# A change to a kernel

A Trainium2 kernel in raw Bass. Each change is traced through the code before it is run; then its result is given, and at the end why.

## The inputs

The reference program's inputs, by name, type and shape:

~~~text
L0_attn_x: float32 [2, 1024, 128]
L0_attn_Wq: float32 [128, 128]
L0_attn_bq: float32 [128]
L0_attn_Wk: float32 [128, 128]
L0_attn_bk: float32 [128]
L0_attn_Wv: float32 [128, 128]
L0_attn_bv: float32 [128]
L0_attn_Wm: float32 [128, 128]
L0_attn_bm: float32 [128]
L0_ffn_Wg: float32 [16, 128]
L0_ffn_We_gate: float32 [16, 64, 128]
L0_ffn_We_up: float32 [16, 64, 128]
L0_ffn_We_down: float32 [16, 128, 64]
L0_ffn_Ws_gate: float32 [256, 128]
L0_ffn_Ws_up: float32 [256, 128]
L0_ffn_Ws_down: float32 [128, 256]
L0_ffn_Wsg: float32 [1, 128]
~~~

## The kernel

This version passes the check below. Parts that the changes do not touch are left out, as marked.

~~~python
import concourse.bass as bass
from concourse import mybir
from contextlib import ExitStack
F32 = mybir.dt.float32
F32R = mybir.dt.float32r
BF16 = mybir.dt.bfloat16
U32 = mybir.dt.uint32
ALU = mybir.AluOpType
ACT = mybir.ActivationFunctionType
AX = mybir.AxisListType
P = 128
D = 128
B, S = 2, 1024
T = B * S
NT = T // P
CH = 512
TC = CH // P
NCH = T // CH
E, MH, SH = 16, 64, 256
EH = E * MH + SH
NF = EH // P
NR = E + 1
H, HS = 16, 8
SCALE = HS ** -0.5
NQ = 4
HQ = H // NQ
TB = S // P
CB = S // CH
ROWS = 9 * HS
SHIFT = ROWS
VC = HS + 1
EPS = 1e-5
BIG = -1e30
HALF0 = [(0, h, i, 0) for i in range(TC) for h in range(HQ)]
HALF1 = [(1, h, i, p) for i in range(TC) for h in range(HQ) for p in range(2)]
OLD = 5
TURNS = HALF0[:OLD] + ["max1"] + HALF0[OLD:] + HALF1[:2] + ["max0"] + HALF1[2:]
NTURN = len(TURNS)
UNITS = [(cc, j) for cc in range(CB) for j in range(TC * (cc + 1))]
NU = len(UNITS)
NN = B * NQ
def unit_shape(cc, j):
    q0 = max(CH * cc, P * j)
    return q0, CH * (cc + 1) - q0, P * j >= CH * cc
def turn_no(N, k):
    if N == NN:
        return NN * NTURN - 1
    return N * NTURN + k - (1 if N or k > OLD else 0)
def turns_at():
    def cost(turn):
        half, h, i, piece = (0, 0, 0, 0) if isinstance(turn, str) else turn
        return 150 + (CH if half > piece else (i + 1) * P)
# ... lines 53 to 65 left out
TURNS_AT = turns_at()
EARLY = TURNS.index(HALF0[-1]) + 1
NPB = 3
G_BANK, U_BANKS, C_BANKS, Y_BANK, FRONT_BANK, SIDE_BANK = 0, (1, 2), (3, 4), 5, 6, 7
O_BANK, A_BANKS, ST_BANKS = 0, (1, 2, 3, 4), (5, 6, 7)
FRONT_BANK2 = 3
EARLY_KS = [k for k in range(EARLY) if k != OLD]
EARLY_TURNS = len(EARLY_KS)
def bank_of(a):
    return FRONT_BANK if a < EARLY_TURNS else A_BANKS[a % len(A_BANKS)]
def macaron(nc, x_in, w_gate, w_up, w_down, w_route, Wq, bq, Wk, bk, Wv, bv, Wm, bm, out):
    ctx = ExitStack()
    with ctx:
        def sb(name, shape, dt=F32):
            return ctx.enter_context(nc.sbuf_tensor(name, shape, dt))
        def sem(name):
            return ctx.enter_context(nc.semaphore(name))
# ... lines 83 to 149 left out
        qf = [v[:, 0:2 * CH].rearrange("p (s t) -> p s t", s=2) for v in spare]
        qr = [v[:, 2 * CH:4 * CH].rearrange("p (s t) -> p s t", s=2) for v in spare]
        qp = [v[:, 4 * CH:7 * CH].bitcast(BF16).rearrange("p (s a t) -> p s a t", s=2, a=3) for v in spare]
        ps = ctx.enter_context(nc.psum_tensor("ps", [P, 8, CH], F32))
        parts = nc.dram_tensor("parts", [B, CB, NQ, 2, 3, HS, HQ, CH], BF16, kind="Internal").ap()
# ... lines 155 to 170 left out
        vstep = sem("vstep")
        out_stored = sem("out_stored")
        FFN_SEMS = ("ve_ready", "pow_done", "xn_ready", "xT_psum", "xTh_ready", "xTl_ready", "lgT_psum", "lgT_ready",
# ... lines 174 to 182 left out
        qf_ready, part0_ready = sem("qf_ready"), sem("part0_ready")
        rest_ready = sem("rest_ready")
        part1_ready, part2_ready = sem("part1_ready"), sem("part2_ready")
        v_ready = sem("v_ready")
        parts_stored = sem("parts_stored")
# ... lines 188 to 191 left out
        o_ready = sem("o_ready")
        ot_psum, at_done = sem("ot_psum"), sem("at_done")
        atT_psum, atT_ready = sem("atT_psum"), sem("atT_ready")
        mo_psum, xa_added = sem("mo_psum"), sem("xa_added")
        blk = ctx.enter_context(nc.Block())
        def ge(eng, s, v):
            if v > 0:
                eng.wait_ge(s, v)
        def xs(c):
            return x[:, c * TC:(c + 1) * TC, :]
# ... lines 202 to 220 left out
            def store_parts(k):
                sp.wait_ge(part2_ready, k + 1)
                for n in range(NQ):
                    sp.dma_start(parts[k // CB, k % CB, n, :, :, :, :, :].rearrange("s a d h t -> (d h) (s a) t"),
                                 qp[k % 2][n * HQ * HS:(n + 1) * HQ * HS, :, :, :].rearrange("p s a t -> p (s a) t"))\
                        .then_inc(parts_stored, 16)
            def load_stack(b, n, chunks):
                for c in chunks:
                    def stacked(w, a0, a1):
                        return parts[b, c, n, w, a0:a1, :, :, :].rearrange("a d h t -> (a d) (h t)")
                    sp.dma_start(Ks[0:ROWS, n, c, :, :].rearrange("r h t -> r (h t)"),
                                 stacked(1, 0, 3).unsqueeze(0).broadcast_to([3, 3 * HS, HQ * CH])).then_inc(stack_loaded[n], 16)
                    for a in range(3):
                        sp.dma_start(Qs[a * 3 * HS:(a + 1) * 3 * HS, n, c, :, :].rearrange("r h t -> r (h t)"),
                                     stacked(0, a, a + 1).unsqueeze(0).broadcast_to([3, HS, HQ * CH])).then_inc(stack_loaded[n], 16)
                    if b and c == 0:
                        sp.dma_start(Qs[SHIFT:SHIFT + 2, n, :, :, :].rearrange("a c h t -> a (c h) t"),
                                     pads[0:2, 0, :].unsqueeze(1).broadcast_to([2, CB * HQ, CH])).then_inc(stack_loaded[n], 16)
            def load_shift(N, half):
                sp.wait_ge(a_done, (turn_no(N, TURNS.index("max0")) if half == 0 else turn_no(N + 1, OLD)) + 1)
                for part in range(2):
                    sp.dma_start(Qs[SHIFT + part:SHIFT + part + 1, N % NQ, half, :, :].rearrange("a h t -> a (h t)"),
                                 srow[:, half, part, :]).then_inc(shift_loaded[half], 16)
# ... lines 244 to 264 left out
                sp.wait_ge(ffn_sems[1]["y_added"], c + 1)
# ... lines 266 to 268 left out
        def _(pool):
            done = [0]
            def step(ins):
                done[0] += 1
                ins.then_inc(const_step, 1)
                pool.wait_ge(const_step, done[0])
            def inv_sqrt(k, ready, done, n):
                pool.wait_ge(ready, n + 1)
                pool.tensor_tensor(rstd[:, k, :], ve[:, k, :], neg_half[:], ALU.pow).then_inc(done, 1)
            def front(s, c):
                inv_sqrt(0, s["ve_ready"], s["pow_done"], c)
            def side(c):
                inv_sqrt(1, ve2_ready, pow2_done, c)
# ... lines 282 to 290 left out
            pool.memset(pads[:, 0, :], 0.0)
            pool.memset(pads[:, 1, :], 1.0).then_inc(pads_done, 1)
            step(pool.memset(sel[:], 0.0))
            routed = sel[:, 0:E * MH // P, :].rearrange("r f (s m) -> r f s m", m=MH)
            shared = sel[:, E * MH // P:NF, :]
            for part in range(3):
                pool.affine_select(out=routed, in_=routed, compare_op=ALU.not_equal, fill=1.0, base=-NR * part,
                                   pattern=[[-P // MH, E * MH // P], [-1, P // MH], [0, MH]], channel_multiplier=1)
                step(pool.affine_select(out=shared, in_=shared, compare_op=ALU.not_equal, fill=1.0,
                                        base=-NR * part - E, pattern=[[0, SH // P], [0, P]], channel_multiplier=1))
            pool.memset(ones_row[:], 1.0).then_inc(sel_done, 1)
            pool.wait_ge(high_parts, 4)
            pool.tensor_tensor(wdl[:], wd_in, wdh[:].bitcast(F32), ALU.subtract).then_inc(wdl_ready, 1)
            def low_h(s, g):
                if g < 0:
                    return
                pool.wait_ge(s["hh_ready"], g + 1)
                pool.tensor_tensor(hl[:, g % 2, :], hid_h[:, g % 2, :], hh[:, g % 2, :].bitcast(F32), ALU.subtract)\
                    .then_inc(s["hl_ready"], 1)
            for c in range(NCH):
                for f in range(NF):
                    low_h(s, c * NF + f - 2)
                    if f == 0 and c + 1 < NCH:
                        front(s, c + 1)
                    if c and f == 5:
                        side(c - 1)
                    if c == 0 and f == 3:
                        pool.memset(Vs[:], 1.0).then_inc(vpads_done, 1)
                    if c == 0 and f == 6:
                        step(pool.memset(mask[:], 0.0))
                        last = mask[:, CH - P:CH]
                        pool.affine_select(out=last, in_=last, compare_op=ALU.is_ge, fill=BIG, base=0,
                                           pattern=[[-1, P]], channel_multiplier=1).then_inc(mask_done, 1)
            low_h(s, NCH * NF - 2)
            low_h(s, NCH * NF - 1)
            side(NCH - 1)
            for U in range(NN * NU):
                cc, j = UNITS[U % NU]
                if unit_shape(cc, j)[2]:
                    pool.wait_ge(exp_done, (U + 1) * HQ)
                    v = pr[:, U % NPB, :, 0:P]
                    pool.affine_select(out=v, in_=v, compare_op=ALU.is_ge, fill=0.0, base=0,
# ... lines 333 to 344 left out
        def _(act):
            class Ffn:
                def __init__(self, s):
                    self.s = s
                def silu(self, c, f):
                    s, g = self.s, c * NF + f
                    act.wait_ge(s["g_psum"], g + 1)
                    ge(act, s["su_done"], g - 1)
                    act.activation(sg[:, f % 2, :], ps[:, G_BANK, :], ACT.Silu).then_inc(s["sg_ready"], 1)
                def evac_xT(self, c, bank=FRONT_BANK):
                    act.wait_ge(self.s["xT_psum"], c + 1)
                    act.activation(xTh[:, c % 2, :], ps[:, bank, :], ACT.Copy).then_inc(self.s["xTh_ready"], 1)
                def evac_lgT(self, c, bank=FRONT_BANK):
                    act.wait_ge(self.s["lgT_psum"], c + 1)
                    act.activation(lgT[:], ps[0:NR, bank, :], ACT.Copy).then_inc(self.s["lgT_ready"], 1)
                def tanh(self, c):
                    act.wait_ge(self.s["dz_ready"], c + 1)
                    act.activation(th[:], dz[:], ACT.Tanh, scale=0.5).then_inc(self.s["th_ready"], 1)
                def evac_cT(self, c, bank=FRONT_BANK):
                    act.wait_ge(self.s["cT_psum"], c + 1)
                    act.activation(cT[:, c % 2, :], ps[0:3 * NR, bank, 0:CH // 2].bitcast(BF16), ACT.Copy)\
                        .then_inc(self.s["cT_ready"], 1)
                def high_h(self, g):
                    if g < 0:
                        return
                    act.wait_ge(self.s["h_ready"], g + 1)
                    ge(act, self.s["h_used"], g - 1)
                    act.activation(hh[:, g % 2, :], hid_h[:, g % 2, :], ACT.Copy).then_inc(self.s["hh_ready"], 1)
                def evac_y(self, c):
                    act.wait_ge(self.s["h_used"], (c + 1) * NF)
                    ge(act, self.s["yb_psum"], c)
                    act.activation(yT, ps[:, Y_BANK, :], ACT.Copy).then_inc(self.s["yT_ready"], 1)
                def run(self, before):
                    for c in range(NCH):
                        for f in range(NF):
                            if c and f == 0:
                                self.evac_cT(c)
                            if c and f == 3:
                                self.evac_y(c - 1)
                            if c + 1 < NCH:
                                if f == 3:
                                    self.evac_xT(c + 1)
                                if f == 5:
                                    self.evac_lgT(c + 1)
                            before(c, f)
                            if c or f:
                                self.silu(c, f)
                            self.high_h(c * NF + f - 2)
                            if f == 7 and c + 1 < NCH:
                                self.tanh(c + 1)
                    self.high_h(NCH * NF - 2)
                    self.high_h(NCH * NF - 1)
                    self.evac_y(NCH - 1)
            def evac_xTa(k, bank=SIDE_BANK):
                act.wait_ge(xTa_psum, k + 1)
                ge(act, v_psum, k)
                act.activation(xTa[:], ps[:, bank, :], ACT.Copy).then_inc(xTa_ready, 1)
            def evac_qk(k, s):
                act.wait_ge(qk_psum, 2 * k + s + 1)
                ge(act, part2_ready, k)
                ge(act, parts_stored, k * NQ * 16)
                bias, scale = (bqs[:, 0:1], SCALE) if s == 0 else (bqk[:, 1:2], 1.0)
                act.activation(qf[k % 2][:, s, :], ps[:, SIDE_BANK, :], ACT.Identity, bias=bias, scale=scale).then_inc(qf_ready, 1)
                act.wait_ge(qf_ready, 2 * k + s + 1)
                act.activation(qp[k % 2][:, s, 0, :], qf[k % 2][:, s, :], ACT.Copy).then_inc(part0_ready, 1)
            def part1(k):
                act.wait_ge(rest_ready, k + 1)
                act.activation(qp[k % 2][:, :, 1, :], qr[k % 2], ACT.Copy).then_inc(part1_ready, 1)
            def side0(c, f):
                if f == 9 and c >= 1:
                    evac_xTa(c - 1)
                if c >= 2:
                    if f == 0:
                        evac_qk(c - 2, 0)
                    if f == 1:
                        evac_qk(c - 2, 1)
                    if f == 3:
                        part1(c - 2)
            def evac_o(K):
                N, cc = K // 2, K % 2
                act.wait_ge(pv_done, N * NU + (TC if cc == 0 else NU))
                if K == 0:
                    act.wait_ge(parts_stored, NCH * NQ * 16)
                act.activation(oT[:, N // NQ, N % NQ, cc * CH:(cc + 1) * CH], ps[:, O_BANK, :], ACT.Copy)\
                    .then_inc(o_ready, 1)
            def evac_atT(k, bank):
                act.wait_ge(atT_psum, k + 1)
                ge(act, mo_psum, k)
                act.activation(atT[:], ps[:, bank, :], ACT.Copy).then_inc(atT_ready, 1)
            def side1(c, f):
                if f == 7 and c < CB:
                    evac_atT(CB + c, SIDE_BANK)
            def high(w, src, loaded):
                act.wait_ge(loaded, 16)
                act.activation(w, src, ACT.Copy).then_inc(high_parts, 1)
# ... lines 440 to 449 left out
            act.wait_ge(attn_w_loaded, 8 * 16)
            act.mul(bqs[:], bqk[:, 0:1], SCALE).then_inc(bqs_ready, 1)
            act.wait_ge(bqs_ready, 1)
            first.run(side0)
            evac_qk(NCH - 2, 0)
            evac_qk(NCH - 2, 1)
            part1(NCH - 2)
            evac_xTa(NCH - 1, FRONT_BANK)
            evac_qk(NCH - 1, 0)
            evac_qk(NCH - 1, 1)
            part1(NCH - 1)
            second = Ffn(ffn_sems[1])
            for U in range(NN * NU):
                N, u = U // NU, U % NU
# ... lines 464 to 483 left out
            evac_o(2 * NN - 1)
            second.silu(0, 0)
            second.evac_cT(0, FRONT_BANK2)
            second.run(side1)
        @blk.tensor
        def _(pe):
            class Ffn:
                def __init__(self, s):
                    self.s = s
                def product(self, dst, high, low, c):
                    pe.matmul(dst, high, xTh[:, c % 2, :], start=True, stop=False)
                    pe.matmul(dst, high, xTl[:, c % 2, :], start=False, stop=False)
                    return pe.matmul(dst, low, xTh[:, c % 2, :], start=False, stop=True)
                def turn_x(self, c, bank=FRONT_BANK):
                    pe.wait_ge(self.s["xn_ready"], c + 1)
                    for t in range(TC):
                        ins = pe.transpose(ps[:, bank, t * P:(t + 1) * P], xn[:, 0, t, :], ident[:])
                    ins.then_inc(self.s["xT_psum"], 1)
                def logits(self, c, bank=FRONT_BANK):
                    pe.wait_ge(self.s["xTl_ready"], c + 1)
                    self.product(ps[0:NR, bank, :], wrh[:], wrl[:], c).then_inc(self.s["lgT_psum"], 1)
                def turn_logits(self, c, bank=FRONT_BANK):
                    pe.wait_ge(self.s["lgT_ready"], c + 1)
                    for t in range(TC):
                        ins = pe.transpose(ps[:, bank, t * NR:(t + 1) * NR], lgT[:, t * P:(t + 1) * P], ident[0:NR, 0:NR])
                    ins.then_inc(self.s["lg_psum"], 1)
                def turn_weights(self, c, bank=FRONT_BANK):
                    pe.wait_ge(self.s["cp_ready"], c + 1)
                    for t in range(TC):
                        ins = pe.transpose(ps[0:3 * NR, bank, 0:CH // 2].bitcast(BF16)[:, t * P:(t + 1) * P],
                                           cp[:, t, :, :].rearrange("p a r -> p (a r)"), identb[:])
                    ins.then_inc(self.s["cT_psum"], 1)
                def up(self, c, f):
                    s, g = self.s, c * NF + f
                    ge(pe, s["sg_ready"], g)
                    self.product(ps[:, G_BANK, :], wgh[:, f, :], wgl[:, f, :], c).then_inc(s["g_psum"], 1)
                    ge(pe, s["su_done"], g - 1)
                    self.product(ps[:, U_BANKS[f % 2], :], wuh[:, f, :], wul[:, f, :], c).then_inc(s["u_psum"], 1)
                def weights(self, c, f):
                    s, g = self.s, c * NF + f
                    if f == 0:
                        pe.wait_ge(s["cT_ready"], c + 1)
                    ge(pe, s["h_ready"], g - 1)
                    pe.matmul(ps[:, C_BANKS[f % 2], :], sel[:, f, :], cT[:, c % 2, :], start=True, stop=True)\
                        .then_inc(s["c_psum"], 1)
                def down(self, g):
                    if g < 0:
                        return
                    c, f = divmod(g, NF)
                    if g == 0:
                        pe.wait_ge(wdl_ready, 1)
                    pe.wait_ge(self.s["hh_ready"], g + 1)
                    if f == 0:
                        ge(pe, self.s["yT_ready"], c)
                    y, high = ps[:, Y_BANK, :], hh[:, f % 2, :]
                    pe.matmul(y, wdh[:, f, :], high, start=f == 0, stop=False)
                    pe.matmul(y, wdl[:, f, :], high, start=False, stop=False)
                    pe.wait_ge(self.s["hl_ready"], g + 1)
                    pe.matmul(y, wdh[:, f, :], hl[:, f % 2, :], start=False, stop=f == NF - 1).then_inc(self.s["h_used"], 1)
                def turn_y(self, c, bank=SIDE_BANK):
                    pe.wait_ge(self.s["yT_ready"], c + 1)
                    for t in range(TC):
                        ins = pe.transpose(ps[:, bank, t * P:(t + 1) * P], yT[:, t * P:(t + 1) * P], ident[:])
                    ins.then_inc(self.s["yb_psum"], 1)
                def run(self, early, after):
                    for c in range(NCH):
                        for f in range(NF):
                            early(c, f, 0)
                            if c or f:
                                self.up(c, f)
                            early(c, f, 1)
                            self.weights(c, f)
                            self.down(c * NF + f - 3)
                            if c + 1 < NCH:
                                if f == 2:
                                    self.turn_x(c + 1)
                                if f == 4:
                                    self.logits(c + 1)
                                if f == 5:
                                    self.turn_logits(c + 1)
                                if f == 9:
                                    self.turn_weights(c + 1)
                            after(c, f)
                    self.down(NCH * NF - 3)
                    self.down(NCH * NF - 2)
                    self.down(NCH * NF - 1)
            first, second = Ffn(ffn_sems[0]), Ffn(ffn_sems[1])
            def turn_xa(k, bank=SIDE_BANK):
                pe.wait_ge(xn2_ready, k + 1)
                for t in range(TC):
                    ins = pe.transpose(ps[:, bank, t * P:(t + 1) * P], xn[:, 1, t, :], ident[:])
                ins.then_inc(xTa_psum, 1)
            def project_qk(k, s):
                if s == 0:
                    pe.wait_ge(xTa_ready, k + 1)
                else:
                    pe.wait_ge(qf_ready, 2 * k + 1)
                pe.matmul(ps[:, SIDE_BANK, :], (wq, wk)[s][:], xTa[:], start=True, stop=True).then_inc(qk_psum, 1)
            def project_v(k):
                pe.wait_ge(qf_ready, 2 * k + 2)
                for t in range(TC):
                    ins = pe.matmul(ps[:, SIDE_BANK, t * P:(t + 1) * P], xTa[:, t * P:(t + 1) * P], wv[:],
                                    start=True, stop=True)
                ins.then_inc(v_psum, 1)
            def side0(c, f):
                if c >= 2:
                    if f == 0:
                        project_qk(c - 2, 1)
                    if f == 1:
                        project_v(c - 2)
                if c >= 1:
                    if f == 4:
                        ge(pe, v_ready, c - 1)
                        first.turn_y(c - 1)
                    if f == 8:
                        turn_xa(c - 1)
                    if f == 9:
                        project_qk(c - 1, 0)
            def a_turn(N, k):
                n, a = N % NQ, turn_no(N, k)
                if k == 0:
                    pe.wait_ge(stack_loaded[n], (4 if N == 0 else 8 if N < NQ else 17) * 16)
                    if N == 0:
                        pe.wait_ge(pads_loaded, 2 * 16)
                if N == 0 and k == EARLY:
                    pe.wait_ge(stack_loaded[0], 8 * 16)
                bank, turn = bank_of(a), TURNS[k]
                ge(pe, a_done, a if a < EARLY_TURNS else max(EARLY_TURNS, a - len(A_BANKS) + 1))
                if turn == "max0" or turn == "max1":
                    if turn == "max0":
                        half, M = 0, N
                        pe.wait_ge(a_done, turn_no(N, TURNS.index(HALF0[-1])) + 1)
                    else:
                        half, M = 1, N - 1
                        pe.wait_ge(max1_ready, M + 1)
                    pe.transpose(ps[0:HQ * TC, bank, 0:P],
                                 mmx[:, M % 2, half, :, :].rearrange("p h i -> p (h i)"), ident[:]).then_inc(a_psum, 1)
                    return
                half, h, i, piece = turn
                w = CH if half > piece else (i + 1) * P
                pe.matmul(ps[:, bank, 0:w], Qs[:, n, half, h, i * P:(i + 1) * P], Ks[:, n, piece, h, 0:w],
                          start=True, stop=True).then_inc(a_psum, 1)
            def early(c, f, half):
                if c == NCH - 1 and 2 * f < EARLY_TURNS:
                    if f == half == 0:
                        pe.wait_ge(first.s["cT_ready"], NCH)
                    a_turn(0, EARLY_KS[2 * f + half])
            def scores_t(U, h):
                N, (cc, j) = U // NU, UNITS[U % NU]
                n, i = N % NQ, U * HQ + h
                ge(pe, exp_done, i - 2)
                if h == 0 and j == 0:
                    pe.wait_ge(shift_loaded[cc], (N + 1) * 2 * 16)
                w = unit_shape(cc, j)[1]
                pe.matmul(ps[:, ST_BANKS[i % 3], 0:w],
                          Ks[:, n, j // TC, h, (j % TC) * P:(j % TC + 1) * P],
                          Qs[:, n, cc, h, CH - w:CH], start=True, stop=True).then_inc(st_psum, 1)
            def pv(U):
# ... lines 642 to 652 left out
                ins.then_inc(pv_done, 1)
            def turn_o(k, i, bank):
                for n in range(NQ):
                    t0 = (k % CB) * CH + i * P
                    ins = pe.transpose(ps[:, bank, n * P:(n + 1) * P], oT[:, k // CB, n, t0:t0 + P], ident[:])
                ins.then_inc(ot_psum, 1)
            def turn_at(k, bank):
                pe.wait_ge(at_done, (k + 1) * TC)
                for t in range(TC):
                    ins = pe.transpose(ps[:, bank, t * P:(t + 1) * P], at[:, t, :], ident[:])
                ins.then_inc(atT_psum, 1)
            def project_out(k, bank):
                pe.wait_ge(atT_ready, k + 1)
                for t in range(TC):
                    v = ps[:, bank, t * P:(t + 1) * P]
                    pe.matmul(v, atT[:, t * P:(t + 1) * P], wm[:], start=True, stop=False)
                    ins = pe.matmul(v, ones_row[:], bmr[:], start=False, stop=True)
                ins.then_inc(mo_psum, 1)
            def side1(c, f):
                k = CB + c
                if c < CB:
                    if f < TC:
                        if f == 0:
                            pe.wait_ge(o_ready, 2 * NN)
                            ge(pe, xa_added, k if c else 0)
                        else:
                            pe.wait_ge(at_done, k * TC + f)
                        turn_o(k, f, SIDE_BANK)
                    if f == 6:
                        ge(pe, second.s["y_added"], c)
                        turn_at(k, SIDE_BANK)
                    if f == 8:
                        project_out(k, SIDE_BANK)
                if c and f == 4:
                    if c < CB:
                        pe.wait_ge(at_done, (k + 1) * TC)
                    else:
                        pe.wait_ge(xa_added, NCH)
                    second.turn_y(c - 1)
            pe.wait_ge(ident_done, 1)
            first.turn_x(0)
            pe.wait_ge(wrl_ready, 1)
# ... lines 695 to 758 left out
        def _(dve):
            steps = [0]
            def step(ins):
                steps[0] += 1
                ins.then_inc(vstep, 1)
                dve.wait_ge(vstep, steps[0])
            def statistics(k, c, ready):
                for t in range(TC):
                    ins = dve.bn_stats(st[:, k, t, :], x[:, c * TC + t, :])
                step(ins)
                for t in range(TC):
                    ins = dve.bn_aggr(mv[:, k, t, :], st[:, k, t, :])
                step(ins)
                dve.tensor_scalar(ve[:, k, :], mv[:, k, :, 1], EPS, None, ALU.add).then_inc(ready, 1)
            def normalise_x(k, c, done, xn_ready):
                dve.wait_ge(done, c + 1)
                for t in range(TC):
                    ins = dve.tensor_scalar(xn[:, k, t, :], x[:, c * TC + t, :], mv[:, k, t, 0:1], rstd[:, k, t:t + 1],
                                            ALU.subtract, ALU.mult)
                ins.then_inc(xn_ready, 1)
            class Ffn:
                def __init__(self, s):
                    self.s = s
                def stats(self, c):
                    statistics(0, c, self.s["ve_ready"])
                def norm(self, c):
                    ge(dve, self.s["xT_psum"], c)
                    normalise_x(0, c, self.s["pow_done"], self.s["xn_ready"])
                def low_xT(self, c, bank=FRONT_BANK):
                    dve.wait_ge(self.s["xTh_ready"], c + 1)
                    dve.tensor_tensor(xTl[:, c % 2, :], ps[:, bank, :], xTh[:, c % 2, :].bitcast(F32), ALU.subtract)\
                        .then_inc(self.s["xTl_ready"], 1)
                def route(self, c, bank=FRONT_BANK):
                    s = self.s
                    dve.wait_ge(s["lg_psum"], c + 1)
                    dve.tensor_copy(lg[:], ps[:, bank, 0:TC * NR].rearrange("p (t r) -> p t r", r=NR)).then_inc(s["lg_read"], 1)
                    dve.wait_ge(s["lg_read"], c + 1)
                    for t in range(TC):
                        ins = dve.max(mx8[:, t, :], lg[:, t, 0:E])
                    step(ins)
                    dve.tensor_tensor(dz[:, 0, :], mx8[:, :, 1], mx8[:, :, 0], ALU.subtract)
                    dve.tensor_copy(dz[:, 1, :], lg[:, :, E]).then_inc(s["dz_ready"], 1)
                def experts(self, c):
                    for t in range(TC):
                        ins = dve.max_index(ix8[:, t, :], mx8[:, t, :], lg[:, t, 0:E])
                    step(ins)
                    step(dve.tensor_copy(ixf[:], ix8[:, :, 0:2]))
                    numbers = iota_e[:].unsqueeze(1).broadcast_to([P, TC, E])
                    dve.tensor_tensor(e1[:], numbers, ixf[:, :, 0:1].broadcast_to([P, TC, E]), ALU.is_equal)
                    step(dve.tensor_tensor(e2[:], numbers, ixf[:, :, 1:2].broadcast_to([P, TC, E]), ALU.is_equal))
                def weigh(self, c):
                    s = self.s
                    dve.wait_ge(s["th_ready"], c + 1)
                    step(dve.tensor_scalar(rw[:, 0:2, :], th[:], 1.0, 0.25, ALU.add, ALU.mult))
                    dve.tensor_copy(cf[:, :, E], rw[:, 1, :])
                    step(dve.tensor_scalar(rw[:, 2, :], rw[:, 0, :], -1.0, 0.5, ALU.mult, ALU.add))
                    dve.tensor_tensor(e1[:], e1[:], rw[:, 2, :].unsqueeze(2).broadcast_to([P, TC, E]), ALU.mult)
                    step(dve.tensor_tensor(e2[:], e2[:], rw[:, 0, :].unsqueeze(2).broadcast_to([P, TC, E]), ALU.mult))
                    step(dve.tensor_tensor(cf[:, :, 0:E], e1[:], e2[:], ALU.add))
                    ge(dve, s["cT_psum"], c)
                    step(dve.tensor_copy(cp[:, :, 0, :], cf[:]))
                    step(dve.tensor_tensor(cr[:], cf[:], cp[:, :, 0, :], ALU.subtract))
                    step(dve.tensor_copy(cp[:, :, 1, :], cr[:]))
                    dve.tensor_tensor(cp[:, :, 2, :], cr[:], cp[:, :, 1, :], ALU.subtract).then_inc(s["cp_ready"], 1)
                def times_u(self, g):
                    s, f = self.s, g % NF
                    dve.wait_ge(s["sg_ready"], g + 1)
                    dve.wait_ge(s["u_psum"], g + 1)
                    ge(dve, s["h_ready"], g - 2)
                    dve.tensor_tensor(su[:, g % 3, :], ps[:, U_BANKS[f % 2], :], sg[:, f % 2, :], ALU.mult).then_inc(s["su_done"], 1)
                def times_c(self, g):
                    if g < 0:
                        return
                    s, f = self.s, g % NF
                    dve.wait_ge(s["su_done"], g + 1)
                    dve.wait_ge(s["c_psum"], g + 1)
                    ge(dve, s["hl_ready"], g - 1)
                    dve.tensor_tensor(hid_h[:, f % 2, :], ps[:, C_BANKS[f % 2], :], su[:, g % 3, :], ALU.mult).then_inc(s["h_ready"], 1)
                def add_y(self, c, bank=SIDE_BANK):
                    dve.wait_ge(self.s["yb_psum"], c + 1)
                    dve.tensor_tensor(xs(c), ps[:, bank, :].rearrange("p (t d) -> p t d", d=D), xs(c), ALU.add)\
                        .then_inc(self.s["y_added"], 1)
                def run(self, early, after):
                    for c in range(NCH):
                        for f in range(NF):
                            early(c, f, 0)
                            self.times_u(c * NF + f)
                            if c and f == 5:
                                self.add_y(c - 1)
                            early(c, f, 1)
                            self.times_c(c * NF + f - 1)
                            if c + 1 < NCH:
                                if f == 0:
                                    self.stats(c + 1)
                                if f == 1:
                                    self.norm(c + 1)
                                if f == 3:
                                    self.low_xT(c + 1)
                                if f == 6:
                                    self.route(c + 1)
                                if f == 7:
                                    self.experts(c + 1)
                                if f == 8:
                                    self.weigh(c + 1)
                            after(c, f)
                    self.times_c(NCH * NF - 1)
            first, second = Ffn(ffn_sems[0]), Ffn(ffn_sems[1])
            def stats_a(k):
                dve.wait_ge(first.s["y_added"], k + 1)
                statistics(1, k, ve2_ready)
            def norm_a(k):
                ge(dve, xTa_psum, k)
                normalise_x(1, k, pow2_done, xn2_ready)
            def rest(k):
                dve.wait_ge(part0_ready, 2 * k + 2)
                dve.tensor_tensor(qr[k % 2], qf[k % 2], qp[k % 2][:, :, 0, :], ALU.subtract).then_inc(rest_ready, 1)
            def add_v(k):
                dve.wait_ge(v_psum, k + 1)
                j = (k % CB) * TC
                if k == 0:
                    dve.wait_ge(vpads_done, 1)
                dve.tensor_tensor(Vs[:, k // CB, j:j + TC, :, 0:HS],
                                  ps[:, SIDE_BANK, :].rearrange("p (t h d) -> p t h d", h=H, d=HS),
                                  bvb[:].rearrange("p (h d) -> p h d", d=HS).unsqueeze(1).broadcast_to([P, TC, H, HS]),
                                  ALU.add).then_inc(v_ready, 1)
            def part2(k):
                dve.wait_ge(part1_ready, k + 1)
                dve.tensor_tensor(qp[k % 2][:, :, 2, :], qr[k % 2], qp[k % 2][:, :, 1, :], ALU.subtract).then_inc(part2_ready, 1)
            def side0(c, f):
                if c >= 1:
                    if f == 5:
                        stats_a(c - 1)
                    if f == 7:
                        norm_a(c - 1)
                if c >= 2:
                    if f == 2:
                        rest(c - 2)
                    if f == 3:
                        add_v(c - 2)
                    if f == 4:
                        part2(c - 2)
            def early(c, f, half):
                if c == NCH - 1 and 2 * f < EARLY_TURNS:
                    a_turn(0, EARLY_KS[2 * f + half])
            def a_turn(N, k):
                a = turn_no(N, k)
                dve.wait_ge(a_psum, a + 1)
                bank, turn = bank_of(a), TURNS[k]
                if turn == "max0" or turn == "max1":
                    half = int(turn[3])
                    ge(dve, shift_loaded[half], (N - half) * 2 * 16)
                    step(dve.tensor_scalar(srow[:, half, 0, :], ps[0:HQ * TC, bank, 0:P], -1.0, None, ALU.mult))
                    dve.scalar_tensor_tensor(out=srow[:, half, 1, :], in0=ps[0:HQ * TC, bank, 0:P], scalar=-1.0,
                                             in1=srow[:, half, 0, :], op0=ALU.mult, op1=ALU.subtract).then_inc(a_done, 1)
                    return
                half, h, i, piece = turn
                dst = m2[:, N % 2, h, i, piece:piece + 1] if half else mmx[:, N % 2, 0, h, i:i + 1]
                if half > piece:
                    dve.reduce_max(dst, ps[:, bank, :], AX.X).then_inc(a_done, 1)
                else:
                    w = (i + 1) * P
                    dve.tensor_tensor_reduce(out=ps[:, bank, 0:w], in0=ps[:, bank, 0:w], in1=mask[:, CH - w:CH], scale=1.0,
                                             scalar=-3e38, op0=ALU.add, op1=ALU.max, accum_out=dst).then_inc(a_done, 1)
                if k == NTURN - 1:
                    dve.wait_ge(a_done, a + 1)
                    dve.tensor_tensor(mmx[:, N % 2, 1, :, :], m2[:, N % 2, :, :, 0], m2[:, N % 2, :, :, 1],
                                      ALU.max).then_inc(max1_ready, 1)
            def normalise(k, i, bank):
                dve.wait_ge(ot_psum, k * TC + i + 1)
                heads = ps[:, bank, :].rearrange("p (h v) -> p h v", v=32)
                step(dve.reciprocal(rec[:, i, :], heads[:, :, HS]))
                if i == 0:
                    ge(dve, atT_psum, k)
                dve.tensor_tensor(at[:, i, :].rearrange("p (h d) -> p h d", d=HS), heads[:, :, 0:HS],
                                  rec[:, i, :].unsqueeze(2).broadcast_to([P, H, HS]), ALU.mult).then_inc(at_done, 1)
            def add_out(k, bank):
                dve.wait_ge(mo_psum, k + 1)
                dve.tensor_tensor(xs(k), ps[:, bank, :].rearrange("p (t d) -> p t d", d=D), xs(k), ALU.add).then_inc(xa_added, 1)
            def side1(c, f):
                if c < CB:
                    if 1 <= f <= TC:
                        normalise(CB + c, f - 1, SIDE_BANK)
                    if f == 9:
                        add_out(CB + c, SIDE_BANK)
                        dve.wait_ge(xa_added, CB + c + 1)
            def low(n, w, src, high):
                dve.wait_ge(high_parts, n)
                dve.tensor_tensor(w, src, high.bitcast(F32), ALU.subtract).then_inc(low_parts, 1)
            dve.wait_ge(x_first_loaded, 16)
            first.stats(0)
            first.norm(0)
            dve.wait_ge(high_parts, 1)
            dve.tensor_tensor(wrl[:], wr_in, wrh[:].bitcast(F32), ALU.subtract).then_inc(wrl_ready, 1)
            first.low_xT(0)
            low(2, wgl[:], wg_in, wgh[:])
# ... lines 954 to 956 left out
            first.experts(0)
            first.weigh(0)
            dve.wait_ge(x_rest_loaded, 16)
            dve.wait_ge(attn_w_loaded, 8 * 16)
            first.run(early, side0)
            for k in range(EARLY, NTURN):
                a_turn(0, k)
                if k == EARLY + 3:
                    rest(NCH - 2)
                if k == EARLY + 4:
                    first.add_y(NCH - 1, FRONT_BANK)
                    stats_a(NCH - 1)
                if k == EARLY + 6:
                    part2(NCH - 2)
                if k == EARLY + 8:
                    norm_a(NCH - 1)
                if k == EARLY + 9:
                    add_v(NCH - 2)
                if k == EARLY + 20:
                    rest(NCH - 1)
                if k == EARLY + 22:
                    add_v(NCH - 1)
                if k == EARLY + 24:
                    part2(NCH - 1)
            for N in range(1, NN):
                for k in range(NTURN):
                    a_turn(N, k)
# ... lines 984 to 986 left out
            add_out(0, A_BANKS[1])
            dve.wait_ge(xa_added, 1)
            for i in range(TC):
                normalise(1, i, A_BANKS[i])
# ... lines 991 to 993 left out
            add_out(1, A_BANKS[1])
            dve.wait_ge(xa_added, 2)
            second.route(0, FRONT_BANK2)
            second.experts(0)
            second.weigh(0)
            second.run(lambda c, f, half: None, side1)
            second.add_y(NCH - 1)
_OUT = ("out_dram", (B, S, D))
def kernel(**inputs):
# ... lines 1003 to 1021 left out
    args = [nc.dram_tensor(n, v.shape, mybir.dt.from_np(v.dtype), kind="ExternalInput").ap() for n, v in arrays.items()]
    args.append(nc.dram_tensor(_OUT[0], (T, D), F32, kind="ExternalOutput").ap())
# ... lines 1024 to 1027 left out
~~~

## The check

Each version is built for the chip and then run in the instruction-level simulator with its race detector on. The run must end, and the outputs must be finite and agree with the reference within bounds. A version can fail by a data race, a semaphore race, a deadlock, NaN or inf, wrong values, a read of memory that it has not written, or a refusal by the build. The simulator fills memory that was never written with NaN and refuses most reads of bytes that still belong to an earlier tile.

## Change 1, to the kernel above

~~~diff
--- before.py
+++ after.py
@@ -71,6 +71,7 @@
 FRONT_BANK2 = 3
 EARLY_KS = [k for k in range(EARLY) if k != OLD]
 EARLY_TURNS = len(EARLY_KS)
+SECOND_Y = {(CB, 0): 0, (CB, 4): 1, (NCH - 1, 4): 2}
 def bank_of(a):
     return FRONT_BANK if a < EARLY_TURNS else A_BANKS[a % len(A_BANKS)]
 def macaron(nc, x_in, w_gate, w_up, w_down, w_route, Wq, bq, Wk, bk, Wv, bv, Wm, bm, out):
@@ -312,7 +313,7 @@
                     low_h(s, c * NF + f - 2)
                     if f == 0 and c + 1 < NCH:
                         front(s, c + 1)
-                    if c and f == 5:
+                    if c and f == 6:
                         side(c - 1)
                     if c == 0 and f == 3:
                         pool.memset(Vs[:], 1.0).then_inc(vpads_done, 1)
@@ -323,7 +324,17 @@
                                            pattern=[[-1, P]], channel_multiplier=1).then_inc(mask_done, 1)
             low_h(s, NCH * NF - 2)
             low_h(s, NCH * NF - 1)
+            def rest(k):
+                pool.wait_ge(part0_ready, 2 * k + 2)
+                pool.tensor_tensor(qr[k % 2], qf[k % 2], qp[k % 2][:, :, 0, :], ALU.subtract).then_inc(rest_ready, 1)
+            def part2(k):
+                pool.wait_ge(part1_ready, k + 1)
+                pool.tensor_tensor(qp[k % 2][:, :, 2, :], qr[k % 2], qp[k % 2][:, :, 1, :], ALU.subtract).then_inc(part2_ready, 1)
+            rest(NCH - 2)
             side(NCH - 1)
+            part2(NCH - 2)
+            rest(NCH - 1)
+            part2(NCH - 1)
             for U in range(NN * NU):
                 cc, j = UNITS[U % NU]
                 if unit_shape(cc, j)[2]:
@@ -374,11 +385,9 @@
                     act.wait_ge(self.s["h_used"], (c + 1) * NF)
                     ge(act, self.s["yb_psum"], c)
                     act.activation(yT, ps[:, Y_BANK, :], ACT.Copy).then_inc(self.s["yT_ready"], 1)
-                def run(self, before):
+                def run(self, before, after):
                     for c in range(NCH):
                         for f in range(NF):
-                            if c and f == 0:
-                                self.evac_cT(c)
                             if c and f == 3:
                                 self.evac_y(c - 1)
                             if c + 1 < NCH:
@@ -389,7 +398,10 @@
                             before(c, f)
                             if c or f:
                                 self.silu(c, f)
+                            if c and f == 0:
+                                self.evac_cT(c)
                             self.high_h(c * NF + f - 2)
+                            after(c, f)
                             if f == 7 and c + 1 < NCH:
                                 self.tanh(c + 1)
                     self.high_h(NCH * NF - 2)
@@ -401,11 +413,12 @@
                 act.activation(xTa[:], ps[:, bank, :], ACT.Copy).then_inc(xTa_ready, 1)
             def evac_qk(k, s):
                 act.wait_ge(qk_psum, 2 * k + s + 1)
-                ge(act, part2_ready, k)
-                ge(act, parts_stored, k * NQ * 16)
+                ge(act, part2_ready, k - 1)
                 bias, scale = (bqs[:, 0:1], SCALE) if s == 0 else (bqk[:, 1:2], 1.0)
                 act.activation(qf[k % 2][:, s, :], ps[:, SIDE_BANK, :], ACT.Identity, bias=bias, scale=scale).then_inc(qf_ready, 1)
+            def part0(k, s):
                 act.wait_ge(qf_ready, 2 * k + s + 1)
+                ge(act, parts_stored, (k - 1) * NQ * 16)
                 act.activation(qp[k % 2][:, s, 0, :], qf[k % 2][:, s, :], ACT.Copy).then_inc(part0_ready, 1)
             def part1(k):
                 act.wait_ge(rest_ready, k + 1)
@@ -418,6 +431,12 @@
                         evac_qk(c - 2, 0)
                     if f == 1:
                         evac_qk(c - 2, 1)
+            def side0_after(c, f):
+                if c >= 2:
+                    if f == 0:
+                        part0(c - 2, 0)
+                    if f == 1:
+                        part0(c - 2, 1)
                     if f == 3:
                         part1(c - 2)
             def evac_o(K):
@@ -450,13 +469,17 @@
             act.wait_ge(attn_w_loaded, 8 * 16)
             act.mul(bqs[:], bqk[:, 0:1], SCALE).then_inc(bqs_ready, 1)
             act.wait_ge(bqs_ready, 1)
-            first.run(side0)
+            first.run(side0, side0_after)
             evac_qk(NCH - 2, 0)
+            part0(NCH - 2, 0)
             evac_qk(NCH - 2, 1)
+            part0(NCH - 2, 1)
             part1(NCH - 2)
             evac_xTa(NCH - 1, FRONT_BANK)
             evac_qk(NCH - 1, 0)
+            part0(NCH - 1, 0)
             evac_qk(NCH - 1, 1)
+            part0(NCH - 1, 1)
             part1(NCH - 1)
             second = Ffn(ffn_sems[1])
             for U in range(NN * NU):
@@ -484,7 +507,7 @@
             evac_o(2 * NN - 1)
             second.silu(0, 0)
             second.evac_cT(0, FRONT_BANK2)
-            second.run(side1)
+            second.run(side1, lambda c, f: None)
         @blk.tensor
         def _(pe):
             class Ffn:
@@ -513,10 +536,11 @@
                         ins = pe.transpose(ps[0:3 * NR, bank, 0:CH // 2].bitcast(BF16)[:, t * P:(t + 1) * P],
                                            cp[:, t, :, :].rearrange("p a r -> p (a r)"), identb[:])
                     ins.then_inc(self.s["cT_psum"], 1)
-                def up(self, c, f):
+                def up(self, c, f, between=lambda: None):
                     s, g = self.s, c * NF + f
                     ge(pe, s["sg_ready"], g)
                     self.product(ps[:, G_BANK, :], wgh[:, f, :], wgl[:, f, :], c).then_inc(s["g_psum"], 1)
+                    between()
                     ge(pe, s["su_done"], g - 1)
                     self.product(ps[:, U_BANKS[f % 2], :], wuh[:, f, :], wul[:, f, :], c).then_inc(s["u_psum"], 1)
                 def weights(self, c, f):
@@ -549,7 +573,9 @@
                     for c in range(NCH):
                         for f in range(NF):
                             early(c, f, 0)
-                            if c or f:
+                            if c and f == 0:
+                                self.up(c, f, lambda: self.turn_weights(c))
+                            elif c or f:
                                 self.up(c, f)
                             early(c, f, 1)
                             self.weights(c, f)
@@ -561,8 +587,6 @@
                                     self.logits(c + 1)
                                 if f == 5:
                                     self.turn_logits(c + 1)
-                                if f == 9:
-                                    self.turn_weights(c + 1)
                             after(c, f)
                     self.down(NCH * NF - 3)
                     self.down(NCH * NF - 2)
@@ -624,10 +648,8 @@
                 pe.matmul(ps[:, bank, 0:w], Qs[:, n, half, h, i * P:(i + 1) * P], Ks[:, n, piece, h, 0:w],
                           start=True, stop=True).then_inc(a_psum, 1)
             def early(c, f, half):
-                if c == NCH - 1 and 2 * f < EARLY_TURNS:
-                    if f == half == 0:
-                        pe.wait_ge(first.s["cT_ready"], NCH)
-                    a_turn(0, EARLY_KS[2 * f + half])
+                if c == NCH - 1 and 1 <= f <= EARLY_TURNS // 2:
+                    a_turn(0, EARLY_KS[2 * (f - 1) + half])
             def scores_t(U, h):
                 N, (cc, j) = U // NU, UNITS[U % NU]
                 n, i = N % NQ, U * HQ + h
@@ -671,24 +693,23 @@
             def side1(c, f):
                 k = CB + c
                 if c < CB:
-                    if f < TC:
-                        if f == 0:
-                            pe.wait_ge(o_ready, 2 * NN)
-                            ge(pe, xa_added, k if c else 0)
-                        else:
-                            pe.wait_ge(at_done, k * TC + f)
-                        turn_o(k, f, SIDE_BANK)
+                    if f == 0:
+                        pe.wait_ge(o_ready, 2 * NN)
+                        ge(pe, xa_added, k if c else 0)
+                        turn_o(k, 0, SIDE_BANK)
+                        turn_o(k, 1, FRONT_BANK)
+                    if f in (2, 4):
+                        pe.wait_ge(at_done, k * TC + f // 2)
+                        turn_o(k, 1 + f // 2, SIDE_BANK)
                     if f == 6:
-                        ge(pe, second.s["y_added"], c)
                         turn_at(k, SIDE_BANK)
                     if f == 8:
                         project_out(k, SIDE_BANK)
-                if c and f == 4:
-                    if c < CB:
-                        pe.wait_ge(at_done, (k + 1) * TC)
-                    else:
+                if (c, f) in SECOND_Y:
+                    if c == CB:
                         pe.wait_ge(xa_added, NCH)
-                    second.turn_y(c - 1)
+                    ge(pe, second.s["y_added"], SECOND_Y[c, f])
+                    second.turn_y(SECOND_Y[c, f])
             pe.wait_ge(ident_done, 1)
             first.turn_x(0)
             pe.wait_ge(wrl_ready, 1)
@@ -843,13 +864,9 @@
                         for f in range(NF):
                             early(c, f, 0)
                             self.times_u(c * NF + f)
-                            if c and f == 5:
-                                self.add_y(c - 1)
                             early(c, f, 1)
                             self.times_c(c * NF + f - 1)
                             if c + 1 < NCH:
-                                if f == 0:
-                                    self.stats(c + 1)
                                 if f == 1:
                                     self.norm(c + 1)
                                 if f == 3:
@@ -861,6 +878,8 @@
                                 if f == 8:
                                     self.weigh(c + 1)
                             after(c, f)
+                            if f == 9 and c + 2 < NCH:
+                                self.stats(c + 2)
                     self.times_c(NCH * NF - 1)
             first, second = Ffn(ffn_sems[0]), Ffn(ffn_sems[1])
             def stats_a(k):
@@ -887,6 +906,7 @@
             def side0(c, f):
                 if c >= 1:
                     if f == 5:
+                        first.add_y(c - 1)
                         stats_a(c - 1)
                     if f == 7:
                         norm_a(c - 1)
@@ -898,8 +918,8 @@
                     if f == 4:
                         part2(c - 2)
             def early(c, f, half):
-                if c == NCH - 1 and 2 * f < EARLY_TURNS:
-                    a_turn(0, EARLY_KS[2 * f + half])
+                if c == NCH - 1 and 1 <= f <= EARLY_TURNS // 2:
+                    a_turn(0, EARLY_KS[2 * (f - 1) + half])
             def a_turn(N, k):
                 a = turn_no(N, k)
                 dve.wait_ge(a_psum, a + 1)
@@ -936,11 +956,16 @@
                 dve.tensor_tensor(xs(k), ps[:, bank, :].rearrange("p (t d) -> p t d", d=D), xs(k), ALU.add).then_inc(xa_added, 1)
             def side1(c, f):
                 if c < CB:
-                    if 1 <= f <= TC:
-                        normalise(CB + c, f - 1, SIDE_BANK)
+                    if f == 1:
+                        normalise(CB + c, 0, SIDE_BANK)
+                        normalise(CB + c, 1, FRONT_BANK)
+                    if f in (3, 5):
+                        normalise(CB + c, (f + 1) // 2, SIDE_BANK)
                     if f == 9:
                         add_out(CB + c, SIDE_BANK)
                         dve.wait_ge(xa_added, CB + c + 1)
+                if (c, f - 1) in SECOND_Y:
+                    second.add_y(SECOND_Y[c, f - 1])
             def low(n, w, src, high):
                 dve.wait_ge(high_parts, n)
                 dve.tensor_tensor(w, src, high.bitcast(F32), ALU.subtract).then_inc(low_parts, 1)
@@ -957,27 +982,19 @@
             first.experts(0)
             first.weigh(0)
             dve.wait_ge(x_rest_loaded, 16)
+            first.stats(1)
             dve.wait_ge(attn_w_loaded, 8 * 16)
             first.run(early, side0)
             for k in range(EARLY, NTURN):
                 a_turn(0, k)
-                if k == EARLY + 3:
-                    rest(NCH - 2)
                 if k == EARLY + 4:
                     first.add_y(NCH - 1, FRONT_BANK)
                     stats_a(NCH - 1)
-                if k == EARLY + 6:
-                    part2(NCH - 2)
                 if k == EARLY + 8:
                     norm_a(NCH - 1)
-                if k == EARLY + 9:
                     add_v(NCH - 2)
-                if k == EARLY + 20:
-                    rest(NCH - 1)
                 if k == EARLY + 22:
                     add_v(NCH - 1)
-                if k == EARLY + 24:
-                    part2(NCH - 1)
             for N in range(1, NN):
                 for k in range(NTURN):
                     a_turn(N, k)
@@ -995,6 +1012,7 @@
             dve.wait_ge(xa_added, 2)
             second.route(0, FRONT_BANK2)
             second.experts(0)
+            second.stats(1)
             second.weigh(0)
             second.run(lambda c, f, half: None, side1)
             second.add_y(NCH - 1)
~~~

### Trace

1. Hunks, in order.
 - `SECOND_Y` is new: keys (2,0), (2,4), (3,4) map to chunks 0, 1, 2.
 - Pool: `side(c - 1)` moves from f=5 to f=6. `rest` and `part2` for k=2,3 move to Pool after its FFN loop (qf, qr, qp; part0/rest/part1/part2_ready).
 - ACT: `evac_cT(c)` moves behind `silu`. `evac_qk` is split, giving `part0`, and its waits drop by one chunk (part2_ready, parts_stored). `run` gets an `after`.
 - PE: `turn_weights` moves from (c-1,9) to between the two products of `up(c, 0)` (bank 6). Early turns shift to f=1..8.
 - PE `side1`: `turn_o(k, 1, FRONT_BANK)` is new, and turns 2 and 3 go to f=2,4. `turn_y` follows `SECOND_Y`.
 - DVE: `add_y` moves into the side functions, `stats(c + 2)` goes to f=9, `normalise(..., 1, FRONT_BANK)` is new, and the tail `rest`/`part2` are removed.

2. Constants: EH = 16*64+256 = 1280, so NF = 10; NCH = 4, TC = 4, CB = 2, HQ = 4. TURNS holds 5, "max1", then 11 more of HALF0, so EARLY = 17 and EARLY_TURNS = 16. The new condition `1 <= f <= EARLY_TURNS // 2` gives f=1..8 and indices 0..15 on both PE and DVE. All 16 turns are issued, in the same order on both.

3. Removed early wait: the `cT_ready` wait guarded bank 6 before early turn 0. Now `weights(3, 0)` executes `pe.wait_ge(s["cT_ready"], c + 1)` with value 4, and turn 0 is issued at (3,1), later on PE. That wait closes the question.

4. Moved `turn_weights(c)`. Does PE wait on ACT while ACT waits on PE? PE at (c,0) issues the gate product with its g_psum increment, then waits `cp_ready` c+1, which DVE supplied at (c-1,8). ACT's `silu` needs only that g_psum. It then runs `evac_cT`, and PE waits for cT_ready in `weights`. No cycle. The DVE read of bank 6 in `route` at (c-1,6) precedes cp_ready. `weigh(c + 1)` needs cT_psum c+1, supplied at PE (c,0), before DVE (c,8).

5. `stats(c + 2)` at (c,9). Are ve and mv of chunk c+1 still needed? `norm(c+1)` ran at DVE (c,1) after waiting pow_done, so Pool had read ve, and DVE's own `step` waits at f=6 to 8 (`route`, `experts`, `weigh`) cover its mv reads. In the second FFN `stats(2)` at (0,9) reads x chunk 2. `add_out(2)` runs in `after(0, 9)` with its xa_added wait of 3, before `stats`. `first.stats(1)` stands after the x_rest_loaded wait and `second.stats(1)` after xa_added 2. `stats(3)` at (1,9) follows the xa_added wait of 4.

6. Pool tail: `rest(2)` waits part0_ready 6, which ACT gives after `first.run`. Pool `side(3)` waits ve2_ready 4 from DVE's EARLY+4. `norm_a(3)` at EARLY+8 waits pow2_done 4, so it follows. `part2(2)` waits part1_ready 3, which needs only rest_ready 3. ACT's `evac_qk(3, s)` now waits part2_ready 2. No cycle is visible. All operands are SBUF, as Pool requires.

7. Relaxed store wait: `part0(k)` overwrites qp[k%2] after parts_stored reaches (k-1)*64. For k=2 that is 64, for k=3 it is 128. Could store k-1 supply part of the count? That depends on whether SP waits between its stores. The SP order lies in the left-out lines 244 to 264, and chunks 0 and 1 must be stored before their stacks are loaded, so a wait is likely there. Nothing is concluded from unseen lines.

8. `SECOND_Y`. PE (2,0) waits xa_added 4, given at DVE (1,9), then `turn_y(0)`. ACT's `evac_y(1)` at (2,3) waits yb_psum 1, which is present. `down(20)` at PE (2,3) waits yT_ready 2, present. DVE `add_y(0)` runs at (2,1), and `turn_y(1)` at (2,4) waits y_added 1. `add_y(1)` at (2,5) and `turn_y(2)` at (3,4) with y_added 2 also match. The counts close. yT now stays live from (1,3) to (2,0); its backing allocation is left out.

9. New bank 6 use, write side. PE at (c,0), c=0 or 1, issues `turn_o(k, 1, FRONT_BANK)`. For c=1, ACT's read in `evac_cT(1)` is finished, because `weights(1, 0)` waited cT_ready 2 just before. The write into bank 6 is safe against the preceding reader.

10. New bank 6 use, read side. DVE reads it in `normalise(CB + c, 1, FRONT_BANK)` within `after(c, 1)`: a reciprocal of `heads[:, :, HS]`, a step wait, and the multiply that increments at_done. The next PE write of bank 6 is `turn_x(c + 1)` at (c,2). Which wait orders that write behind the read?
 - Its own wait is `pe.wait_ge(self.s["xn_ready"], c + 1)` with argument c+1, so value c+2. DVE gives that in `self.norm(c + 1)` at f=1, which stands in front of `after(c, f)`. It therefore fires before both normalise calls.
 - The new `pe.wait_ge(at_done, k * TC + f // 2)` at f=2 is in `after(c, 2)`, behind `turn_x`. Its value is k*TC+1, which covers only normalise 0 anyway.

11. Transitive waits on PE up to that point, c=0, g=2: `up(0, 2)` waits sg_ready 2 and su_done 1, the latter from times_u(0) at DVE f=0. `weights(0, 2)` waits h_ready 1, which is times_c(0), issued at DVE f=1 before `norm`. `down(-1)` returns. For c=1, g=12: su_done 11 is times_u(10) at f=0, h_ready 11 is times_c(10) at f=1 before `norm`, and `down(9)` waits hh_ready and hl_ready 10, older still. sg_ready 12 needs silu(11), which waits su_done 10. Pool's low_h waits hh_ready, which ACT gives after h_ready and h_used, and stands behind `front`'s ve_ready wait, all of them older. No chain reaches a DVE instruction after `norm(c + 1)`.

12. The pair is thus unordered: PE transposes x into bank 6, while DVE may still read the attention output in the same bank and all four quadrants. Waiting xn_ready releases PE exactly as DVE starts normalise 0, with two step waits and a multiply before normalise 1 is done reading. The Trainium skill's PSUM page states that a TensorE write and a VectorE read of one bank and quadrant collide unless semaphores keep them apart. Overwritten heads would also give wrong values.

13. Remaining place: turns 2 and 3 in SIDE_BANK. PE (c,2) waits at_done k*TC+1, so normalise 0 has read bank 7. At (c,4) the value k*TC+2 only covers normalise 1, while bank 7 was last read by normalise 2 at DVE (c,3). at_done would need k*TC+3. At g=4, PE's `weights` waits h_ready 3, times_c(2) at DVE f=3, in front of `after(c, 3)`. However `logits(c + 1)` at (c,4) waits xTl_ready c+2, from `low_xT` at DVE f=3, also in front of `after`. So `turn_o(k, 3, SIDE_BANK)` is unordered against normalise 2 as well.

14. Correction to step 13: at (c,4) `k * TC + f // 2` is k*TC+2. normalise 0 and 1 at DVE f=1 give exactly +2 and normalise 2 gives +3, so the second gap is real. Both gaps are write-after-read on PSUM.

15. Ranking: step 7 is unproven. The bank 6 gap at second FFN c=0, f=2 comes first and lacks any ordering edge; the bank 7 gap at f=4 follows. No earlier deadlock or illegal operand was found. The forecast is a data race on PSUM between PE transposes and DVE's normalise reads.

Verdict before the run: it fails with a data race (chance of passing: 4 in 100).

### Result

The version failed with a data race.

~~~text
PsumBankConflict: PSUM bank conflict (core 0): DVE READ(ps) and the earlier PE WRITE(ps) both use PSUM bank 6, partitions 0-31, and nothing orders them: the earlier instruction is PE instruction #1788 and engine DVE is only synchronized with PE instructions through #1776.
Prior Instruction I-5175 :  PE Matmult out=[dt.float32@ps_set+3456:[[4096, 128], [1, 128]]] in=[dt.float32@ident_set:[[128, 128], [1, 128]], dt.float32@xn_set+384:[[1024, 128], [1, 128]]] start_tensor_calc=True stop_tensor_calc=True is_transpose=True tile_size=(128, 128) tile_position=(0, 0)  update:S[xT_psum1]++1
Current Instruction I-7530 : DVE Reciprocal wait:S[ot_psum]>=10 out=[dt.float32@rec_set+16:[[64, 128], [1, 16]]] in=[dt.float32@ps_set+3080:[[4096, 128], [32, 16]]]  update:S[vstep]++1
~~~

## Trying a fix

Step 10 found this: `ot_psum` >= 10 is k=2, i=1 in `normalise`, reading bank 6, and the unordered PE write is `turn_x(1)` at (0,2). PE needs `at_done` k*TC+2 at f=1, before `turn_x`; step 14's bank 7 gap needs k*TC+3.

~~~diff
--- before.py
+++ after.py
@@ -699,6 +699,8 @@
                         turn_o(k, 0, SIDE_BANK)
                         turn_o(k, 1, FRONT_BANK)
+                    if f == 1:
+                        pe.wait_ge(at_done, k * TC + 2)
                     if f in (2, 4):
-                        pe.wait_ge(at_done, k * TC + f // 2)
+                        pe.wait_ge(at_done, k * TC + f - 1)
                         turn_o(k, 1 + f // 2, SIDE_BANK)
                     if f == 6:
~~~

Each PE write now follows the multiply that last reads its bank: `turn_x(c + 1)` follows normalise 1, and `turn_o(k, 3, SIDE_BANK)` follows normalise 2. The new risk is a deadlock. At (c,1) DVE needs only `u_psum`, `sg_ready`, `pow_done` and `ot_psum` values issued by then, and at (c,3) only `turn_x` and `turn_o(k, 2)` from f=2. Left-out aliases such as that of yT remain a small risk. Chance of passing: 88 in 100.

The patched version passed the check.

The run confirms that the patched version, not run on a chip, passes; no run tested either of its two changed waits alone. It cures both gaps, but the wait at f=1 also holds back PE's work of f=2 that stands before `turn_x`, an overlap given up. A wait just before `turn_x` would spare it. "DVE needs only" is false: `times_c` also waits `c_psum` and `hl_ready`, `norm` waits `xT_psum`, and `low_xT` waits `xTh_ready`.

## Why change 1 failed

The rule is that of the Trainium skill's PSUM page: a PE write and a DVE read of one bank and quadrant need an ordering edge.

Before the change, `side1` put its `turn_o` calls in `SIDE_BANK` alone, and each later one waited for the normalise just before it.

A chip could be harmed, depending on timing: the page gives PSUM_COLLISION and wrong reads for an overlap, and an earlier overwrite replaces the heads.

The trace in hindsight. The forecast of the trace was right. Steps 10 to 12 decided it: `xn_ready` "fires before both normalise calls", and step 11 found no other wait that covers the read.
Step 4 is false where it says that ACT's `silu` "needs only that g_psum": it also waits `su_done` g-1. That increment comes from an older `times_u`, so the conclusion of no cycle stands.
The second fault of steps 13 and 14 is real by the code, though no run reported it. The patched version waits k*TC+3 at f=4, so it lacks this fault.
Step 7 rested on left-out SP lines. The patched version leaves that store wait alone and passes, which settles the doubt for the check.

To carry over. When a change puts a tile in a PSUM bank that another stage also writes, find that stage's next write and check that some wait in front of it, direct or through other engines, covers the new reader's completion. When such turns alternate between two banks, recount each wait against the last reader of the bank being rewritten.
